# A change to a kernel

A Trainium2 kernel in raw Bass. Each change is traced through the code before it is run; then its result is given, and at the end why.

## The reference

~~~python
import numpy as np
import jax
import jax.numpy as jnp
def _softmax(x, axis=-1):
    return jax.nn.softmax(x, axis=axis)
def _gelu(x):
    return jax.nn.gelu(x, approximate=True)
def _silu(x):
    return jax.nn.silu(x)
def _sigmoid(x):
    return jax.nn.sigmoid(x)
def _layernorm(x, axis=-1, eps=1e-05):
    m = jnp.mean(x, axis=axis, keepdims=True)
    v = jnp.var(x, axis=axis, keepdims=True)
    return (x - m) / jnp.sqrt(v + eps)
def _scatter_add(tgt, idx, src, axis=0):
    return tgt.at[idx].add(src)
def _segment_sum(src, seg, n):
    return jax.ops.segment_sum(src, seg, n)
kernel_name = 'mk_adj_ffn_d1_adj_r2_af7ca8'
def setup_inputs(seed: int=0):
    np.random.seed(seed)
    _w = jnp.asarray
    def _rec_inputs():
        import jax
        import jax.numpy as jnp
        _gk = jax.random.key(seed)
        x = 7.22e-05 + 1 * jax.random.normal(jax.random.fold_in(_gk, 1), (16, 512, 128), jnp.float32)
        _w = (1.0 + jnp.arange(512, dtype=jnp.float32)) ** (-0.5)
        _w = _w / _w.mean()
        _pij = jnp.clip(0.00390625 * _w[:, None] * _w[None, :], 0.0, 1.0)
        _a = jax.random.uniform(jax.random.fold_in(_gk, 2), (16, 512, 512)) < _pij
        adj = _a.astype(jnp.int32)
        return (x, adj)
    x, adj = _rec_inputs()
    def _L0_gnn_setup():
        import jax, jax.numpy as jnp
        import numpy as np
        B, N, IN_F, OUT_F = (32, 512, 128, 128)
        ALPHA = 0.2
        NEG_INF = -9000000000000000.0
        key = jax.random.key(seed)
        k1, k2, k3, k4 = jax.random.split(key, 4)
        h = jax.random.normal(k1, (B, N, IN_F), dtype=jnp.float32)
        adj = jax.random.randint(k2, (B, N, N), 0, 2, dtype=jnp.int32)
        W = jax.random.normal(k3, (OUT_F, IN_F), dtype=jnp.float32) * 0.05
        a = jax.random.normal(k4, (1, 2 * OUT_F), dtype=jnp.float32) * 0.05
        return {'h': h, 'adj': adj, 'W': W, 'a': a}
    _L0_gnn_all = _L0_gnn_setup()
    _L0_gnn_in = {k: v for k, v in _L0_gnn_all.items() if k in ('W', 'a')}
    del _L0_gnn_all
    def _L0_ffn_setup():
        import math
        import jax, jax.numpy as jnp
        import numpy as np
        CAPACITY_FACTOR = 1.25
        TOP_K = 2
        LN_EPS = 1e-05
        def _layer_norm(x, gamma, beta):
            mu = jnp.mean(x, axis=-1, keepdims=True)
            var = jnp.var(x, axis=-1, keepdims=True)
            return (x - mu) * jax.lax.rsqrt(var + LN_EPS) * gamma + beta
        key = jax.random.key(seed)
        ks = jax.random.split(key, 4)
        B, S, D, F, E = (8, 2048, 128, 256, 8)
        x = jax.random.normal(ks[0], (B, S, D), dtype=jnp.float32)
        Wr = jax.random.normal(ks[1], (D, E), dtype=jnp.float32) / np.sqrt(D)
        br = jnp.zeros((E,), jnp.float32)
        W1 = jax.random.normal(ks[2], (E, D, F), dtype=jnp.float32) / np.sqrt(D)
        b1 = jnp.zeros((E, F), jnp.float32)
        W2 = jax.random.normal(ks[3], (E, F, D), dtype=jnp.float32) / np.sqrt(F)
        b2 = jnp.zeros((E, D), jnp.float32)
        gamma = jnp.ones((D,), jnp.float32)
        beta = jnp.zeros((D,), jnp.float32)
        return {'x': x, 'Wr': Wr, 'br': br, 'W1': W1, 'b1': b1, 'W2': W2, 'b2': b2, 'gamma': gamma, 'beta': beta}
    _L0_ffn_all = _L0_ffn_setup()
    _L0_ffn_in = {k: v for k, v in _L0_ffn_all.items() if k in ('Wr', 'br', 'W1', 'b1', 'W2', 'b2', 'gamma', 'beta')}
    del _L0_ffn_all
    return {'x': x, 'adj': adj, 'L0_gnn_W': _L0_gnn_in['W'], 'L0_gnn_a': _L0_gnn_in['a'], 'L0_ffn_Wr': _L0_ffn_in['Wr'], 'L0_ffn_br': _L0_ffn_in['br'], 'L0_ffn_W1': _L0_ffn_in['W1'], 'L0_ffn_b1': _L0_ffn_in['b1'], 'L0_ffn_W2': _L0_ffn_in['W2'], 'L0_ffn_b2': _L0_ffn_in['b2'], 'L0_ffn_gamma': _L0_ffn_in['gamma'], 'L0_ffn_beta': _L0_ffn_in['beta']}
def reference(x, adj, L0_gnn_W, L0_gnn_a, L0_ffn_Wr, L0_ffn_br, L0_ffn_W1, L0_ffn_b1, L0_ffn_W2, L0_ffn_b2, L0_ffn_gamma, L0_ffn_beta):
    import jax
    import jax.numpy as jnp
    def _L0_gnn_ref(h, adj, W, a):
        import jax, jax.numpy as jnp
        import numpy as np
        B, N, IN_F, OUT_F = (32, 512, 128, 128)
        ALPHA = 0.2
        NEG_INF = -9000000000000000.0
        Wh = jnp.einsum('bni,oi->bno', h, W)
        a1 = a[0, :OUT_F]
        a2 = a[0, OUT_F:]
        si = Wh @ a1
        sj = Wh @ a2
        e = jax.nn.leaky_relu(si[:, :, None] + sj[:, None, :], negative_slope=ALPHA)
        attention = jnp.where(adj > 0, e, NEG_INF)
        attention = jax.nn.softmax(attention, axis=-1)
        h_prime = jnp.einsum('bij,bjo->bio', attention, Wh)
        return jax.nn.elu(h_prime)
    def _L0_ffn_ref(x, Wr, br, W1, b1, W2, b2, gamma, beta):
        import math
        import jax, jax.numpy as jnp
        import numpy as np
        CAPACITY_FACTOR = 1.25
        TOP_K = 2
        LN_EPS = 1e-05
        def _layer_norm(x, gamma, beta):
            mu = jnp.mean(x, axis=-1, keepdims=True)
            var = jnp.var(x, axis=-1, keepdims=True)
            return (x - mu) * jax.lax.rsqrt(var + LN_EPS) * gamma + beta
        B, S, D = x.shape
        E = Wr.shape[1]
        N = B * S
        K = TOP_K
        logits = jnp.mean(x, axis=1) @ Wr + br
        routing_weights = jax.nn.softmax(logits, axis=-1)
        capacity = float(math.ceil(N * CAPACITY_FACTOR / E))
        expected_loads = routing_weights.sum(axis=0) * (N / B)
        scale = jnp.where(expected_loads > capacity, capacity / expected_loads, 1.0)
        routing_weights = jax.nn.softmax(routing_weights * scale, axis=-1)
        rw_tok = jnp.broadcast_to(routing_weights[:, None, :], (B, S, E)).reshape(N, E)
        top_w, top_i = jax.lax.top_k(rw_tok, K)
        top_w = jax.nn.softmax(top_w, axis=-1)
        xf = x.reshape(N, D)
        h = jax.nn.gelu(jnp.einsum('nd,edf->enf', xf, W1) + b1[:, None, :], approximate=False)
        y = jnp.einsum('enf,efd->end', h, W2) + b2[:, None, :]
        w_dense = jnp.zeros((N, E), x.dtype).at[jnp.arange(N)[:, None], top_i].add(top_w)
        out = jnp.einsum('ne,end->nd', w_dense, y).reshape(B, S, D)
        out = _layer_norm(out + x, gamma, beta)
        return out
    x = x + _L0_gnn_ref(_layernorm(x, axis=-1), adj, L0_gnn_W, L0_gnn_a)
    x = x + _L0_ffn_ref(_layernorm(x, axis=-1), L0_ffn_Wr, L0_ffn_br, L0_ffn_W1, L0_ffn_b1, L0_ffn_W2, L0_ffn_b2, L0_ffn_gamma, L0_ffn_beta)
    return x
_drawn_inputs = setup_inputs
def setup_inputs(seed=0):
    import zlib
    import numpy as np
    out = dict(_drawn_inputs(seed))
    spreads = {'L0_ffn_br': (0.0, 0.1),
     'L0_ffn_b1': (0.0, 0.381),
     'L0_ffn_b2': (0.0, 0.28),
     'L0_ffn_gamma': (1.0, 0.2),
     'L0_ffn_beta': (0.0, 0.1)}
    factors = {}
    for name, (base, spread) in spreads.items():
        noise = np.random.default_rng([zlib.crc32(name.encode()), seed]).standard_normal(out[name].shape)
        drawn = base * np.exp(spread * noise) if base else spread * noise
        out[name] = jnp.asarray(drawn.astype(out[name].dtype))
    for name, factor in factors.items():
        out[name] = (out[name] * factor).astype(out[name].dtype)
    return out
~~~

## The kernel

This version passes the check below. Parts that the changes do not touch are left out, as marked.

~~~python
from contextlib import ExitStack
import concourse.bass as bass
from concourse import mybir
F32 = mybir.dt.float32
F32R = mybir.dt.float32r
BF16 = mybir.dt.bfloat16
I32 = mybir.dt.int32
U32 = mybir.dt.uint32
ALU = mybir.AluOpType
ACT = mybir.ActivationFunctionType
AX_X = mybir.AxisListType.X
P = 128
# ... lines 13 to 16 left out
TOP_K = 2
def gat_moe_kernel(nc, x, adj, gnn_w, gnn_a, w_router, b_router, w1, b1, w2, b2, gamma, beta, out):
    B, N, D = x.shape
    E, _, F = w1.shape
    T = N // P
    FC = F // P
    KC = TOP_K * FC
# ... lines 24 to 30 left out
    with ExitStack() as ctx:
        def sb(name, shape, dt=F32):
            return ctx.enter_context(nc.sbuf_tensor(name, shape, dt))
        def psum(name, shape, dt=F32):
            return ctx.enter_context(nc.psum_tensor(name, shape, dt))
        def sem(name):
            return ctx.enter_context(nc.semaphore(name))
# ... lines 38 to 43 left out
        idle_in = sb("idle_in", [P, N], BF16)
# ... lines 45 to 82 left out
        wr_sb = sb("wr_sb", [P, E])
        br_sb = sb("br_sb", [B, E])
        b1_sb = sb("b1_sb", [E, F])
        b2_sb = sb("b2_sb", [E, D])
        expert_iota = sb("expert_iota", [B, E])
        r_logit = sb("r_logit", [B, E])
        r_scaled = sb("r_scaled", [B, E])
        r_exp = sb("r_exp", [B, E])
        r_weight = sb("r_weight", [B, E])
        r_scale = sb("r_scale", [B, E])
# ... lines 93 to 95 left out
        top_idx = sb("top_idx", [B, 8], U32)
        top_idxf = sb("top_idxf", [B, 8])
        top_w = sb("top_w", [B, 4])
        onehot = sb("onehot", [B, TOP_K, E])
        w_diag = sb("w_diag", [B, B, TOP_K])
        onehot_t = sb("onehot_t", [E, B, TOP_K])
        w_dense_t = sb("w_dense_t", [E, B])
        top_exp = sb("top_exp", [B, 2])
        r_neg = sb("r_neg", [B, 1])
        gate_bc = sb("gate_bc", [P, B * TOP_K])
# ... lines 106 to 112 stand in the diff
            def early(name, shape, dt=F32):
                return attention.enter_context(nc.sbuf_tensor(name, shape, dt))
# ... lines 115 to 117 left out
            h_exp = early("h_exp", [P, T * D])
            x1_part = early("x1_part", [P, T * D])
# ... lines 120 to 126 stand in the diff
                 for buf in (logit, prob_t) for q in range(T)]
        zs, zn, out_sb, zg = spare[0:2], spare[2:4], spare[4:6], spare[6]
# ... lines 129 to 132 left out
        lt_ps = [banks[:, 4, :], banks[:, 5, :]]
# ... lines 134 to 137 left out
        hid_ps = [banks[:, i, :] for i in range(4)]
# ... lines 139 to 177 left out
        s_x2t_ps = sem("x2_transposed")
        s_x2t = sem("x2t_ready")
        s_rps = sem("router_psum")
        s_rdve = sem("router_vector")
        s_ract = sem("router_scalar")
# ... lines 183 to 198 stand in the diff
        s_hid_ps = sem("hidden_in_psum")
        s_hid = sem("hidden_ready")
# ... lines 201 to 216 left out
        s_store = [sem("out_stored0"), sem("out_stored1")]
        router_steps = {}
# ... lines 219 to 226 stand in the diff
            def load_x(b):
                if b >= 4:
                    sp.wait_ge(s_x[b % 4], 16 * (b // 4))
                sp.dma_start(x_all[:, b, :].rearrange("p (t d) -> p t d", t=T), x_dram[b]).then_inc(s_x[b % 4], 16)
            def load_small():
                sp.dma_start(beta_less_one[:], beta.rearrange("(a d) -> a d", a=1).to_broadcast([P, D])).then_inc(s_gb, 16)
                sp.dma_start(gamma_bc[:], gamma.rearrange("(a d) -> a d", a=1).to_broadcast([P, D])).then_inc(s_gb, 16)
                sp.dma_start(wr_sb[:], w_router).then_inc(s_rw, 16)
                sp.dma_start(br_sb[:], b_router.rearrange("(a e) -> a e", a=1).to_broadcast([B, E])).then_inc(s_rw, 16)
                sp.dma_start(b1_sb[:], b1).then_inc(s_rw, 16)
                sp.dma_start(b2_sb[:], b2).then_inc(s_rw, 16)
            sp.dma_start(gnn_w_sb[:], gnn_w).then_inc(s_gw, 16)
            sp.dma_start(a_src[:], gnn_a[0:1, 0:D].rearrange("a d -> d a")).then_inc(s_gw, 16)
            sp.dma_start(a_dst[:], gnn_a[0:1, D:2 * D].rearrange("a d -> d a")).then_inc(s_gw, 16)
            load_x(0)
            load_x(1)
            sp.wait_ge(s_adj[0], 16)
            load_x(2)
            load_x(3)
            for b in range(4, B):
# ... lines 247 to 262 stand in the diff
                    sp.wait_ge(s_w2, TOP_K * (b - 1))
# ... lines 264 to 280 stand in the diff
                    sp.wait_ge(s_o, b + 1)
                    sp.dma_start(out_dram[b], out_sb[par].rearrange("p (t d) -> p t d", t=T)).then_inc(s_store[par], 16)
            sp.wait_ge(s_o, B - 1)
            sp.dma_start(out_dram[END], out_sb[0].rearrange("p (t d) -> p t d", t=T)).then_inc(s_store[0], 16)
            for t in range(T):
                sp.wait_ge(s_o_last, t + 1)
                sp.dma_start(out_dram[B - 1, :, t, :], out_sb[1][:, t * D:(t + 1) * D]).then_inc(s_out_last, 16)
            sp.wait_ge(s_out_last, 16 * T)
            sp.wait_ge(s_store[0], 16 * (B // 2))
            sp.wait_ge(s_store[1], 16 * (B // 2 - 1))
        @block.gpsimd
        def _(pool):
# ... lines 293 to 297 left out
            nc.gpsimd.iota(expert_iota[:], pattern=[[1, E]], base=0, channel_multiplier=0,
# ... lines 299 to 304 left out
            def norms(b):
                first, second = b < B, 0 <= b - NORM_LAG <= END
# ... lines 307 to 333 left out
            def scale_x2(b):
# ... lines 335 to 338 left out
                for t in range(T):
# ... lines 340 to 350 stand in the diff
                nc.gpsimd.tensor_scalar(veps2[:, pair], mv2[:, pair, 1], LN_EPS, 1.0, ALU.add, ALU.mult).then_inc(s_n2e, 1)
                pool.wait_ge(s_n2e, 1 + 2 * i)
                nc.gpsimd.tensor_tensor(rstd2[:, pair], veps2[:, pair], minus_half[:, pair], ALU.pow).then_inc(s_n2e, 1)
            def step(n):
                if 0 <= n + 3 <= END + NORM_LAG:
                    norms(n + 3)
                if 0 <= n - 2 <= END:
# ... lines 358 to 365 left out
            norms(2)
# ... lines 367 to 374 stand in the diff
            pool.wait_ge(s_gb, 32)
# ... lines 376 to 390 stand in the diff
                if b >= 1:
# ... lines 392 to 400 left out
                nc.gpsimd.tensor_tensor(nb3[par][:], nm3[:], rstd3[par][:], ALU.mult).then_inc(s_pch3, 1)
# ... lines 402 to 407 stand in the diff
            pool.wait_ge(s_pch3, 4 * (B - 1))
# ... lines 409 to 417 left out
        def _(dve):
            nc.vector.memset(idle_in[:], 1.0).then_inc(s_dconst, 1)
# ... lines 420 to 427 left out
            nc.vector.tensor_scalar(gnn_w_centred[:], gnn_w_sb[:], w_mean[:, 0:1], None, ALU.subtract).then_inc(s_centre, 1)
            def stats1(b):
                dve.wait_ge(s_x[b % 4], 16 * (b // 4) + 16)
                if b >= 2:
                    dve.wait_ge(s_norm, 2 * (b - 1))
                for t in range(0, T, 2):
                    nc.vector.bn_stats(bn12[b % 2][:, 0, t:t + 2, :].rearrange("p t k -> p (t k)"),
                                       x_all[:, b, t * D:(t + 2) * D].rearrange("p (t d) -> p d t", t=2)).then_inc(s_bn1, 1)
            def make_mask(b):
                dve.wait_ge(s_adj[b % 2], 16 * (b // 2) + 16)
                nc.vector.tensor_scalar(mask[:], adj_sb[b % 2][:], 0.0, -MASKED, ALU.is_le, ALU.mult).then_inc(s_mask, 1)
            def masked_max(b, t):
                if t == 0:
                    dve.wait_ge(s_mask, b + 1)
                    dve.wait_ge(s_dst, b + 1)
                nc.vector.tensor_tensor_reduce(out=masked_dst[b % 2][:, t, :], in0=mask[:, t, :], in1=dst_ps, scale=1.0,
                                               scalar=-3e38, op0=ALU.add, op1=ALU.max,
                                               accum_out=dst_max[:, t:t + 1]).then_inc(s_md, 1)
            def shift_max(b):
                dve.wait_ge(s_md, T * b + T)
                nc.vector.tensor_tensor(z_max[:], whx[b % 3][:, :, 1], dst_max[:], ALU.add).then_inc(s_shift, 1)
            def shift_row(b):
                dve.wait_ge(s_shift, 4 * b + 1)
                nc.vector.scalar_tensor_tensor(out=row_max[:], in0=z_max[:], scalar=ALPHA, in1=z_max[:], op0=ALU.mult,
                                               op1=ALU.max).then_inc(s_shift, 1)
            def shift_low(b):
                dve.wait_ge(s_shift, 4 * b + 2)
                if b >= 1:
                    dve.wait_ge(s_leaky, T * b)
                nc.vector.scalar_tensor_tensor(out=shift_neg[:], in0=whx[b % 3][:, :, 1], scalar=ALPHA, in1=row_max[:],
                                               op0=ALU.mult, op1=ALU.subtract).then_inc(s_shift, 1)
            def shift_high(b):
                dve.wait_ge(s_shift, 4 * b + 2)
                nc.vector.tensor_tensor(shift_pos[b % 2][:], whx[b % 3][:, :, 1], row_max[:], ALU.subtract).then_inc(s_shift, 1)
            def logits(b, t):
                if t == 0:
                    dve.wait_ge(s_shift, 4 * b + 4)
                dve.wait_ge(s_leaky, T * b + t + 1)
                if b >= 1:
                    dve.wait_ge(s_lt, T * (b - 1) + t + 1)
                nc.vector.scalar_tensor_tensor(out=logit[:, t, :], in0=masked_dst[b % 2][:, t, :],
                                               scalar=shift_pos[b % 2][:, t:t + 1], in1=leaky[:, t, :],
                                               op0=ALU.add, op1=ALU.max).then_inc(s_logit, 1)
            def invert_sums(b):
                if b >= 1:
                    dve.wait_ge(s_hatt, T * b)
                dve.wait_ge(s_av, T * b + T)
                nc.vector.reciprocal(inv_sum[:], av_ps[:, :, D]).then_inc(s_inv, 1)
            def residual_pos(b):
                dve.wait_ge(s_hatt, T * b + T)
                nc.vector.scalar_tensor_tensor(out=x1_part[:], in0=h_att[:].rearrange("p t d -> p (t d)"), scalar=0.0,
                                               in1=x_all[:, b, :], op0=ALU.max, op1=ALU.add).then_inc(s_x1p, 1)
# ... lines 480 to 491 left out
            def scale_x2_last(t):
                tile = slice(t * D, (t + 1) * D)
                dve.wait_ge(s_n2e, 2 + 2 * (t // 2))
                nc.vector.tensor_scalar(x_all[:, B - 1, tile], x1_all[:, B - 1, tile], mv2[:, t, 0:1], rstd2[:, t:t + 1],
                                        ALU.subtract, ALU.mult).then_inc(s_x2e, 1)
            def step(n):
# ... lines 498 to 513 left out
                if 0 <= n - 1 <= END:
                    invert_sums(n - 1)
                if 0 <= n + 1 <= B - 1:
                    masked_max(n + 1, 1)
                if 0 <= n <= B - 1:
                    logits(n, 2)
                if 0 <= n + 1 <= B - 1:
                    masked_max(n + 1, 2)
                if 0 <= n <= B - 1:
                    logits(n, 3)
                if 0 <= n + 1 <= B - 1:
                    masked_max(n + 1, 3)
                if 0 <= n - 1 <= END:
                    residual_pos(n - 1)
                if 0 <= n + 1 <= B - 1:
                    shift_max(n + 1)
                if 0 <= n + 2 <= B - 1:
                    make_mask(n + 2)
                if 0 <= n + 1 <= B - 1:
                    shift_row(n + 1)
            stats1(0)
            stats1(1)
            make_mask(0)
            for t in range(T):
                masked_max(0, t)
            shift_max(0)
# ... lines 540 to 551 stand in the diff
            masked_max(1, 2)
# ... lines 553 to 562 stand in the diff
                    dve.wait_ge(s_hid_ps, KC * (b - 1))
                dve.wait_ge(s_hi, b + 1)
                nc.vector.tensor_tensor(x2t_lo[par][:], x2t_all[:, b, :], x2t_hi[par][:].bitcast(F32),
                                        ALU.subtract).then_inc(s_x2lo, 1)
# ... lines 567 to 572 left out
            def residual_pos_tile(t):
                b, tile = B - 1, slice(t * D, (t + 1) * D)
# ... lines 575 to 577 left out
            def residual_neg_tile(t):
                b, tile = B - 1, slice(t * D, (t + 1) * D)
# ... lines 580 to 583 left out
            def stats_tile(t):
                b, tile = B - 1, slice(t * D, (t + 1) * D)
# ... lines 586 to 641 left out
            link(nc.vector.reciprocal(r_scale[:], r2_ps[0:B, 0:E]))
# ... lines 643 to 645 left out
            nc.vector.max_index(top_idx[:], top_val[:], r_scaled[:]).then_inc(s_idx, 1)
# ... lines 647 to 649 left out
            link(nc.vector.tensor_copy(top_idxf[:], top_idx[:]))
            for k in range(TOP_K):
# ... lines 652 to 656 left out
            link(nc.vector.tensor_scalar(top_w[:, 0:1], top_exp[:, 1:2], 1.0, r_s2[:, 3:4], ALU.subtract, ALU.mult))
            router_steps["difference"] = rc[0]
            dve.wait_ge(s_rps, 4)
            link(nc.vector.tensor_copy(onehot_t[:], r_ps[0:E, 0:TOP_K * B].rearrange("e (k b) -> e b k", k=TOP_K)))
# ... lines 661 to 664 left out
            link(nc.vector.tensor_tensor(top_w[:, 3:4], top_w[:, 2:3], top_w[:, 1:2], ALU.mult))
# ... lines 666 to 671 stand in the diff
            dve.wait_ge(s_rps, 6)
            link(nc.vector.tensor_copy(gate_bc[:], r_ps[:, 64:64 + B * TOP_K]))
            router_steps["spread"] = rc[0]
            link(nc.vector.tensor_tensor(onehot_t[:], onehot_t[:],
                                         gate_bc[0:E].rearrange("e (b k) -> e b k", k=TOP_K), ALU.mult))
            link(nc.vector.tensor_tensor(w_dense_t[:], onehot_t[:, :, 0], onehot_t[:, :, 1], ALU.add))
            router_steps["dense"] = rc[0]
            dve.wait_ge(s_rps, 7)
# ... lines 680 to 687 stand in the diff
            def add_beta(b):
# ... lines 689 to 713 left out
            def scale_gamma(b):
                par = b % 2
                dve.wait_ge(s_zn, T * b + T)
                if b >= 1:
                    dve.wait_ge(s_o, b)
                nc.vector.tensor_tensor(zg.rearrange("p (t d) -> p t d", t=T), zn[par].rearrange("p (t d) -> p t d", t=T),
                                        gamma_bc[:].unsqueeze(1).to_broadcast([P, T, D]), ALU.mult).then_inc(s_zg, 1)
            def finish(b):
                par = b % 2
                if b >= 2:
                    dve.wait_ge(s_store[par], 16 * (b // 2))
                dve.wait_ge(s_zg, b + 1)
                dve.wait_ge(s_x1b, b + 1)
                nc.vector.tensor_tensor(out_sb[par], zg, x1_all[:, b, :], ALU.add).then_inc(s_o, 1)
            dve.wait_ge(s_gb, 32)
            dve.wait_ge(s_x2, T * END)
# ... lines 730 to 737 stand in the diff
            add_b2(1)
            def step2(n):
# ... lines 740 to 745 left out
                if 0 <= n + 3 <= B - 1:
# ... lines 747 to 752 stand in the diff
                    scale_gamma(n - 1)
                if 0 <= n - 1 <= END - 1:
                    finish(n - 1)
            for n in range(B - 2):
                step2(n)
            def gamma_tile(t):
                par, tile = 1, slice(t * D, (t + 1) * D)
                nc.vector.scalar_tensor_tensor(out=zn[par][:, tile], in0=last_y_ps[t], scalar=mv3[par][:, t, 0:1],
                                               in1=gamma_bc[:], op0=ALU.subtract, op1=ALU.mult).then_inc(s_zg_last, 1)
            def out_tile(t):
                b, par, tile = B - 1, 1, slice(t * D, (t + 1) * D)
# ... lines 764 to 771 left out
            def last_stats(t):
                b, par = B - 1, (B - 1) % 2
                if t == 0:
                    dve.wait_ge(s_mv3, T * (B - 1))
                    dve.wait_ge(s_pch3, 4 * (b - 1))
                dve.wait_ge(s_y_last, t + 1)
# ... lines 778 to 791 stand in the diff
            gamma_tile(1)
            finish(END)
            last_stats(2)
# ... lines 795 to 797 left out
            last_stats(3)
# ... lines 799 to 804 left out
        def _(act):
            def copy_xnt(b):
                act.wait_ge(s_xt_ps, b + 1)
                if b >= 1:
                    act.wait_ge(s_wh_ps, b)
                nc.scalar.copy(xnt[:], tr_ps).then_inc(s_xt, 1)
            def copy_wh(b):
                act.wait_ge(s_wh_ps, b + 1)
                if b < 3:
                    act.wait_ge(s_dconst, 5)
                else:
                    act.wait_ge(s_av, T * (b - 2))
                    act.wait_ge(s_shift, 4 * (b - 2))
                act.wait_ge(s_norm, 2 * b + 2)
                for t in range(T):
                    nc.scalar.activation(whx[b % 3][:, t, 0:D + 2], wh_ps[:, t, 0:D + 2], ACT.Copy,
                                         scale=rstd12[b % 4][:, 0, t:t + 1]).then_inc(s_wh, 1)
            def leaky_part(b, t):
                if t == 0:
                    act.wait_ge(s_shift, 4 * b + 3)
                if b >= 1:
                    act.wait_ge(s_logit, T * (b - 1) + t + 1)
                nc.scalar.activation(leaky[:, t, :], masked_dst[b % 2][:, t, :], ACT.Identity,
                                     bias=shift_neg[:, t:t + 1], scale=ALPHA).then_inc(s_leaky, 1)
# ... lines 829 to 852 left out
            def probs(b, t):
                act.wait_ge(s_lt, T * b + t + 1)
                if b >= 1:
                    act.wait_ge(s_av, T * (b - 1) + t + 1)
                nc.scalar.activation(prob_t[:, t, :], lt_ps[t % 2], ACT.Exp).then_inc(s_prob, 1)
            def copy_x2t(b):
                act.wait_ge(s_x2t_ps, b + 1)
                nc.scalar.activation(x2t_all[:, b, :], tr_ps, ACT.Copy, accum_out=x2_sum[:, b:b + 1]).then_inc(s_x2t, 1)
            def scale_x2_before_last():
                b, c = END, END + NORM_LAG
                act.wait_ge(s_x1, b + 1)
                act.wait_ge(s_n2, 2 * b + 2)
                for t in range(T):
# ... lines 866 to 875 stand in the diff
                if 0 <= n <= B - 1:
                    probs(n, 1)
                if 0 <= n - 1 <= END:
                    exp_h(n - 1)
                if 0 <= n + 2 <= B - 1:
                    copy_wh(n + 2)
                if 0 <= n <= B - 1:
                    probs(n, 2)
                if 0 <= n <= B - 1:
                    probs(n, 3)
                if 0 <= n + 1 <= B - 1:
                    leaky_part(n + 1, 0)
                if 0 <= n + 1 <= B - 1:
                    leaky_part(n + 1, 1)
                if 0 <= n - 2 <= END:
                    copy_x2t(n - 2)
                if 0 <= n + 1 <= B - 1:
                    leaky_part(n + 1, 2)
                if 0 <= n + 1 <= B - 1:
                    leaky_part(n + 1, 3)
                if 0 <= n + 3 <= B - 1:
                    copy_xnt(n + 3)
                if 0 <= n + 1 <= B - 1:
                    probs(n + 1, 0)
            def split_hi(b):
                par = b % 2
                if b >= 2:
                    act.wait_ge(s_hid_ps, KC * (b - 1))
                nc.scalar.copy(x2t_hi[par][:], x2t_all[:, b, :]).then_inc(s_hi, 1)
            copy_xnt(0)
            act.wait_ge(s_prep_ps, 1)
            nc.scalar.copy(wh_weights[:], dst_ps[:, 0:D + 2]).then_inc(s_prep, 1)
            copy_wh(0)
            copy_xnt(1)
            copy_wh(1)
            for t in range(T):
# ... lines 912 to 921 stand in the diff
            probs(B - 1, 2)
# ... lines 923 to 931 stand in the diff
            split_hi(0)
# ... lines 933 to 935 left out
                                 accum_out=r_s1[:, 2:3]).then_inc(s_ract, 1)
# ... lines 937 to 945 stand in the diff
            nc.scalar.activation(top_exp[:], top_val[:, 0:TOP_K], ACT.Exp, bias=r_neg[:]).then_inc(s_ract, 1)
# ... lines 947 to 950 left out
            def norm_z(b):
# ... lines 952 to 955 left out
                for t in range(T):
                    tile = slice(t * D, (t + 1) * D)
                    nc.scalar.activation(zn[par][:, tile], zs[par][:, tile], ACT.Identity, bias=nb3[par][:, t:t + 1],
                                         scale=rstd3[par][:, t:t + 1]).then_inc(s_zn, 1)
            def apply_gelu(b):
                par = b % 2
                if b >= 2:
                    act.wait_ge(s_y, b - 1)
# ... lines 964 to 971 stand in the diff
                if b >= 2:
                    act.wait_ge(s_y, b - 1)
                for k in range(TOP_K):
                    nc.scalar.activation(w2s[par][:, k], w2r[par][:, k], ACT.Copy,
                                         scale=gate_bc[:, b * TOP_K + k:b * TOP_K + k + 1]).then_inc(s_w2, 1)
            act.wait_ge(s_rdve, router_steps["selected"])
            apply_gelu(0)
# ... lines 979 to 987 stand in the diff
                    scale_w2(n + 1)
                if 0 <= n - 1 <= END - 1:
# ... lines 990 to 998 stand in the diff
            def keep_busy(times):
                for _ in range(times):
                    nc.tensor.matmul(lt_ps[0], idle_in[:, 0:P], idle_in[:], start=True, stop=True)
            def transpose_x(b):
                if b >= 5:
                    pe.wait_ge(s_x2t, b - 4)
                if b >= 1:
# ... lines 1006 to 1010 left out
            def project(b):
                pe.wait_ge(s_xt, b + 1)
                if b >= 1:
                    pe.wait_ge(s_wh, T * b)
                for t in range(T):
                    last = nc.tensor.matmul(wh_ps[:, t, 0:D + 2], xnt[:, t * P:(t + 1) * P], wh_weights[:],
                                            start=True, stop=True)
                last.then_inc(s_wh_ps, 1)
# ... lines 1019 to 1026 left out
            def transpose_x2(b):
                if b == B - 1:
                    pe.wait_ge(s_x2e, T)
                elif b == END:
# ... lines 1031 to 1038 left out
                last.then_inc(s_x2t_ps, 1)
# ... lines 1040 to 1086 left out
            keep_busy(8)
# ... lines 1088 to 1096 left out
            project(0)
            keep_busy(5)
            spread_dst(0)
            transpose_x(1)
            keep_busy(2)
            project(1)
# ... lines 1103 to 1112 stand in the diff
            attend(0, 1)
            spread_dst(2)
# ... lines 1115 to 1127 left out
            def stay_warm(times):
                for _ in range(times):
                    nc.tensor.matmul(lt_ps[0], mask[:, 0, 0:P], mask[:, 1, :], start=True, stop=True)
            transpose_x2(B - 3)
            stay_warm(WARM[0])
            transpose_x2(B - 2)
            stay_warm(WARM[1])
# ... lines 1135 to 1143 left out
            nc.tensor.matmul(r_ps[0:B, 0:E], x2_sum[:], wr_sb[:], start=True, stop=True).then_inc(s_rps, 1)
            transpose_x2(B - 1)
            stay_warm(WARM[2])
            pe.wait_ge(s_rdve, router_steps["weighted"])
            nc.tensor.matmul(r2_ps[0:B, 0:E], ones[0:B, 0:B], r_weight[:], start=True, stop=True).then_inc(s_rps, 1)
            stay_warm(WARM[3])
            pe.wait_ge(s_rdve, router_steps["onehot"])
            for k in range(TOP_K):
                last = nc.tensor.transpose(r_ps[0:E, 16 * k:16 * k + B], onehot[:, k, :], ident[0:B, 0:B])
            last.then_inc(s_rps, 1)
            def select_b1():
                pe.wait_ge(s_rdve, router_steps["transposed"])
                oh = onehot_t[:].rearrange("e b k -> e (b k)")
                for c in range(FC):
                    last = nc.tensor.matmul(r2_ps[:, 64 + c * B * TOP_K:64 + (c + 1) * B * TOP_K],
                                            b1_sb[:, c * P:(c + 1) * P], oh, start=True, stop=True)
                last.then_inc(s_rps, 1)
            def spread_gates():
                pe.wait_ge(s_rdve, router_steps["gated"])
                nc.tensor.matmul(r_ps[:, 64:64 + B * TOP_K], ones[0:B, :], w_diag[:].rearrange("b c k -> b (c k)"),
                                 start=True, stop=True).then_inc(s_rps, 1)
# ... lines 1165 to 1190 stand in the diff
                pe.wait_ge(s_w2, TOP_K * b + TOP_K)
                if b >= 2:
                    pe.wait_ge(s_z, b - 1)
                for t in range(T):
                    for kc in range(KC):
                        last = nc.tensor.matmul(y_ps[par][:, t * D:(t + 1) * D], hidden[par][:, kc, t * P:(t + 1) * P],
                                                w2s[par][:, kc // FC, kc % FC, :], start=(kc == 0), stop=(kc == KC - 1))
# ... lines 1198 to 1200 left out
            def last_out_part():
# ... lines 1202 to 1207 left out
                pe.wait_ge(s_hid, KC * b + 1)
                last_residual(3)
                pe.wait_ge(s_w2, TOP_K * b + TOP_K)
                pe.wait_ge(s_hid, KC * b + KC)
                for t in range(T):
                    for kc in range(KC):
                        last = nc.tensor.matmul(last_y_ps[t], hidden[par][:, kc, t * P:(t + 1) * P],
# ... lines 1215 to 1230 stand in the diff
_OUTS = [((16, 512, 128), 'float32')]
def kernel(**inputs):
# ... lines 1233 to 1242 left out
    for i, (shape, dtype) in enumerate(_OUTS):
# ... lines 1244 to 1248 left out
~~~

## The check

Each version is built for the chip and then run in the instruction-level simulator with its race detector on. The run must end, and the outputs must be finite and agree with the reference within bounds. A version can fail by a data race, a semaphore race, a deadlock, NaN or inf, wrong values, a read of memory that it has not written, or a refusal by the build. The simulator fills memory that was never written with NaN and refuses most reads of bytes that still belong to an earlier tile. The race detector takes semaphore waits and drains, with what follows from them, as order. Queue order serves between TensorE's matmuls and transposes, except in the row-tile case below; on another engine it does not order a compute instruction's write after an earlier compute instruction's read, whatever the distance. It also counts as data races, when nothing orders them, two engines on one PSUM bank and 32-partition quadrant, reads included; two matmuls from different row tiles of one tiling mode into one bank and quadrant; and two Pool instructions in which different Q7 cores both read or both write the same 16 partitions, the cores being counted from each operand's start partition. A wait on an engine's compute instruction covers its earlier compute instructions. Most reads of SBUF or PSUM bytes last written under another tensor's name are refused, padding included.

## Change 1, to the kernel above

~~~diff
--- before.py
+++ after.py
@@ -106,7 +106,8 @@
         b1_sel = sb("b1_sel", [P, FC, B * TOP_K])
         b2_rows = sb("b2_rows", [B, D])
         b2_spread = nc.dram_tensor("b2_spread", [B, D], F32, kind="Internal")
-        w1_parts = sb("w1_parts", [P, E, 2, F], F32R)
+        w1_all = sb("w1_all", [P, E, F])
+        w1_raw = [sb(f"w1_raw{i}", [P, TOP_K, F]) for i in range(3)]
         w2r = [sb(f"w2r{i}", [P, TOP_K, FC, D]) for i in range(2)]
         w2s = [sb(f"w2s{i}", [P, TOP_K, FC, D]) for i in range(2)]
         with ExitStack() as attention:
@@ -120,7 +121,7 @@
         b2_mix = sb("b2_mix", [P, B, D])
         x2t_hi = [sb(f"x2t_hi{i}", [P, N], F32R) for i in range(2)]
         x2t_lo = [sb(f"x2t_lo{i}", [P, N], F32R) for i in range(2)]
-        w1_pair = [sb(f"w1_pair{i}", [P, TOP_K, 2, F], F32R) for i in range(2)]
+        w1_pair = [sb(f"w1_pair{i}", [P, TOP_K, 2, F], F32R) for i in range(3)]
         masked_dst = [masked_even, masked_odd]
         hidden = [masked_even, leaky]
         spare = [buf[:].rearrange("p t (u n) -> p (t u) n", u=N // P)[:, q * T:(q + 1) * T, :].rearrange("p t d -> p (t d)")
@@ -183,16 +184,16 @@
         s_idx = sem("top_idx_ready")
         s_b2_row = sem("b2_rows_ready")
         s_b2_out = sem("b2_rows_spread")
-        s_b2mix = [sem("b2_mix_loaded0"), sem("b2_mix_loaded1")]
+        s_b2mix = [sem(f"b2_mix_loaded{i}") for i in range(3)]
         s_n2e = sem("norm2_end_chain")
-        s_pick = [sem("first_w1_copied0"), sem("first_w1_copied1")]
+        s_pick = sem("first_w1_copied")
         s_x1b = sem("x1b_ready")
         s_x2e = sem("x2_last_tiles")
         s_x2f = sem("x2_before_last_ready")
         s_w1raw = sem("w1_raw_loaded")
         s_w1hi = sem("w1_high_parts_ready")
         s_w1lo = sem("w1_low_parts_ready")
-        s_w1 = [sem("w1_loaded0"), sem("w1_loaded1")]
+        s_w1 = [sem(f"w1_loaded{i}") for i in range(3)]
         s_w2r = [sem("w2_loaded0"), sem("w2_loaded1")]
         s_hi = sem("x2t_high_part_ready")
         s_x2lo = sem("x2t_low_part_ready")
@@ -219,8 +220,8 @@
         END = B - 2
         NORM_LAG = 5
         PAIRS = T // 2
-        WARM = (6, 2, 2, 7)
-        B2_FIRST = 4
+        WARM = (11, 3, 2, 7)
+        B2_PARTS = (0, 2, 5, B)
         block = ctx.enter_context(nc.Block())
         @block.sync
         def _(sp):
@@ -247,16 +248,15 @@
                 sp.wait_ge(s_mask, b - 3)
                 load_x(b)
                 if b == 5:
-                    sp.dma_start(w1_parts[:, :, 1, :].bitcast(F32), w1.rearrange("e p f -> p e f")).then_inc(s_w1raw, 16)
+                    sp.dma_start(w1_all[:], w1.rearrange("e p f -> p e f")).then_inc(s_w1raw, 16)
                 if b == 7:
                     load_small()
             def load_w1(b):
-                par = b % 2
-                if b >= 2:
-                    sp.wait_ge(s_hid_ps, KC * (b - 1))
+                if b >= 3:
+                    sp.wait_ge(s_w1lo, b - 2)
                 for k in range(TOP_K):
                     e = sp.value_load(top_idx[b:b + 1, k:k + 1], min_val=0, max_val=E - 1)
-                    sp.dma_start(w1_pair[par][:, k].bitcast(F32), w1_parts[:, e].bitcast(F32)).then_inc(s_w1[par], 16)
+                    sp.dma_start(w1_raw[b % 3][:, k, :], w1[e]).then_inc(s_w1[b % 3], 16)
             def load_w2(b):
                 par = b % 2
                 if b >= 2:
@@ -264,17 +264,15 @@
                 for k in range(TOP_K):
                     e = sp.value_load(top_idx[b:b + 1, k:k + 1], min_val=0, max_val=E - 1)
                     sp.dma_start(w2r[par][:, k, :, :], w2[e].rearrange("(c p) d -> p c d", p=P)).then_inc(s_w2r[par], 16)
-            sp.wait_ge(s_w1lo, 4)
-            sp.wait_ge(s_x2t_ps, B)
             sp.wait_ge(s_idx, 1)
             load_w1(1)
             load_w2(0)
+            load_w1(2)
             load_w2(1)
-            load_w1(2)
-            load_w2(2)
             for n in range(B):
-                if 1 <= n < B - 2:
-                    load_w1(n + 2)
+                if n + 3 < B:
+                    load_w1(n + 3)
+                if n + 2 < B:
                     load_w2(n + 2)
                 if n >= 2:
                     b, par = n - 2, n % 2
@@ -340,11 +338,6 @@
                     tile = slice(t * D, (t + 1) * D)
                     nc.gpsimd.tensor_scalar(x_all[:, b, tile], x1_all[:, b, tile], rstd12[c % 4][:, 1, t:t + 1],
                                             nb2[c % 2][:, t:t + 1], ALU.mult, ALU.add).then_inc(s_x2, 1)
-            def split_w1_lo(part):
-                es = slice(part * E // 4, (part + 1) * E // 4)
-                pool.wait_ge(s_w1hi, part + 1)
-                nc.gpsimd.tensor_tensor(w1_parts[:, es, 1, :], w1_parts[:, es, 1, :].bitcast(F32),
-                                        w1_parts[:, es, 0, :].bitcast(F32), ALU.subtract).then_inc(s_w1lo, 1)
             def norm2_last_pair(i):
                 pair = slice(2 * i, 2 * i + 2)
                 pool.wait_ge(s_mv2, 2 * i + 2)
@@ -367,8 +360,6 @@
             load_adj(3)
             for n in range(B):
                 step(n)
-                if 5 <= n < 9:
-                    split_w1_lo(n - 5)
             norms(END + NORM_LAG)
             for i in range(PAIRS):
                 norm2_last_pair(i)
@@ -376,15 +367,19 @@
             nc.gpsimd.tensor_scalar(beta_less_one[:], beta_less_one[:], -1.0, 1.0, ALU.add, ALU.mult).then_inc(s_const, 1)
             pool.wait_ge(s_const, 4)
             pool.wait_ge(s_idx, 1)
-            e = pool.value_load(top_idx[0:1, 1:2], min_val=0, max_val=E - 1)
-            pool.wait_ge(s_w1lo, 4)
-            nc.gpsimd.tensor_copy(w1_pair[0][:, 1], w1_parts[:, e]).then_inc(s_pick[1], 1)
+            pool.wait_ge(s_w1raw, 16)
+            for k in range(TOP_K):
+                e = pool.value_load(top_idx[0:1, k:k + 1], min_val=0, max_val=E - 1)
+                nc.gpsimd.tensor_copy(w1_raw[0][:, k, :], w1_all[:, e]).then_inc(s_pick, 1)
             pool.wait_ge(s_b2_row, 1)
             nc.gpsimd.dma_start(b2_spread[:, :], b2_rows[:]).then_inc(s_b2_out, 16)
             pool.wait_ge(s_b2_out, 16)
-            for i, part in enumerate((slice(0, B2_FIRST), slice(B2_FIRST, B))):
+            def load_b2(i):
+                part = slice(B2_PARTS[i], B2_PARTS[i + 1])
                 nc.gpsimd.dma_start(b2_mix[:, part, :], b2_spread[part, :].rearrange("(a b) d -> a b d", a=1).to_broadcast(
                     [P, part.stop - part.start, D])).then_inc(s_b2mix[i], 16)
+            load_b2(0)
+            load_b2(1)
             def norm3(b):
                 par = b % 2
                 base = 4 * b
@@ -402,6 +397,8 @@
             def step2(n):
                 if 0 <= n <= B - 1:
                     norm3(n)
+                if n == 0:
+                    load_b2(2)
             for n in range(B - 1):
                 step2(n)
             b, par = B - 1, (B - 1) % 2
@@ -540,12 +537,10 @@
             shift_row(0)
             shift_low(0)
             shift_high(0)
+            stats1(2)
             make_mask(1)
-            stats1(2)
-            stats1(3)
-            stats1(4)
+            logits(0, 0)
             masked_max(1, 0)
-            logits(0, 0)
             logits(0, 1)
             masked_max(1, 1)
             logits(0, 2)
@@ -553,10 +548,36 @@
             logits(0, 3)
             masked_max(1, 3)
             shift_max(1)
+            stats1(3)
+            shift_row(1)
+            shift_low(1)
+            shift_high(1)
             make_mask(2)
-            shift_row(1)
-            for n in range(1, B):
+            stats1(4)
+            stats1(5)
+            masked_max(2, 0)
+            logits(1, 0)
+            logits(1, 1)
+            invert_sums(0)
+            masked_max(2, 1)
+            logits(1, 2)
+            masked_max(2, 2)
+            logits(1, 3)
+            masked_max(2, 3)
+            residual_pos(0)
+            shift_max(2)
+            make_mask(3)
+            shift_row(2)
+            for n in range(2, B):
                 step(n)
+            def split_w1_lo(b):
+                if b == 0:
+                    dve.wait_ge(s_pick, TOP_K)
+                if b >= 3:
+                    dve.wait_ge(s_hid_ps, KC * (b - 2))
+                dve.wait_ge(s_w1hi, b + TOP_K)
+                nc.vector.tensor_tensor(w1_pair[b % 3][:, :, 1, :], w1_raw[b % 3][:],
+                                        w1_pair[b % 3][:, :, 0, :].bitcast(F32), ALU.subtract).then_inc(s_w1lo, 1)
             def split_x2t_lo(b):
                 par = b % 2
                 if b >= 2:
@@ -666,6 +687,7 @@
             for k in range(TOP_K):
                 link(nc.vector.tensor_scalar(w_diag[:, :, k], ident[0:B, 0:B], top_w[:, 2 + k:3 + k], None, ALU.mult))
             router_steps["gated"] = rc[0]
+            split_w1_lo(0)
             dve.wait_ge(s_rps, 5)
             link(nc.vector.tensor_copy(b1_sel[:], r2_ps[:, 64:64 + FC * B * TOP_K].rearrange("p (c n) -> p c n", c=FC)))
             router_steps["selected"] = rc[0]
@@ -680,8 +702,8 @@
             nc.vector.tensor_copy(b2_rows[:], r2_ps[0:B, 128:128 + D]).then_inc(s_b2_row, 1)
             def add_b2(b):
                 par = b % 2
-                if b == B2_FIRST:
-                    dve.wait_ge(s_b2mix[1], 16)
+                if b in B2_PARTS[1:3]:
+                    dve.wait_ge(s_b2mix[B2_PARTS.index(b)], 16)
                 nc.vector.tensor_tensor(x_all[:, b, :].rearrange("p (t d) -> p t d", t=T),
                                         x_all[:, b, :].rearrange("p (t d) -> p t d", t=T),
                                         b2_mix[:, b, :].unsqueeze(1).to_broadcast([P, T, D]), ALU.add).then_inc(s_x2b, 1)
@@ -730,8 +752,10 @@
             dve.wait_ge(s_x2f, T)
             dve.wait_ge(s_const, 4)
             add_beta(0)
+            split_w1_lo(1)
             add_beta(1)
             split_x2t_lo(2)
+            split_w1_lo(2)
             dve.wait_ge(s_b2mix[0], 16)
             dve.wait_ge(s_x2t_ps, B)
             add_b2(0)
@@ -747,6 +771,8 @@
                     split_x2t_lo(n + 3)
                 if 0 <= n <= B - 1:
                     aggregate3(n)
+                if 0 <= n + 3 <= B - 1:
+                    split_w1_lo(n + 3)
                 if 0 <= n + 2 <= B - 1:
                     add_b2(n + 2)
                 if 0 <= n - 1 <= END - 1:
@@ -778,14 +804,14 @@
                 nc.vector.bn_stats(bn3[:, t, :], last_y_ps[t]).then_inc(s_bn3_last, 1)
                 dve.wait_ge(s_bn3_last, t + 1)
                 nc.vector.bn_aggr(mv3[par][:, t, :], bn3[:, t, :]).then_inc(s_mv3_last, 1)
+            scale_gamma(END - 1)
+            finish(END - 1)
             sum_z(END)
             stats3(END)
             aggregate3(END)
-            scale_gamma(END - 1)
-            finish(END - 1)
             last_stats(0)
+            last_stats(1)
             scale_gamma(END)
-            last_stats(1)
             dve.wait_ge(s_zg, END)
             dve.wait_ge(s_mv3_last, 2)
             gamma_tile(0)
@@ -866,10 +892,6 @@
                     tile = slice(t * D, (t + 1) * D)
                     nc.scalar.activation(x_all[:, b, tile], x1_all[:, b, tile], ACT.Identity, bias=nb2[c % 2][:, t:t + 1],
                                          scale=rstd12[c % 4][:, 1, t:t + 1]).then_inc(s_x2f, 1)
-            def split_w1_hi(part):
-                es = slice(part * E // 4, (part + 1) * E // 4)
-                act.wait_ge(s_w1raw, 16)
-                nc.scalar.copy(w1_parts[:, es, 0, :], w1_parts[:, es, 1, :].bitcast(F32)).then_inc(s_w1hi, 1)
             def step(n):
                 if 0 <= n - 1 <= END:
                     normalize(n - 1)
@@ -912,10 +934,16 @@
                 leaky_part(0, t)
             copy_xnt(2)
             probs(0, 0)
-            for n in range(B - 1):
+            copy_wh(2)
+            probs(0, 1)
+            probs(0, 2)
+            probs(0, 3)
+            for t in range(T):
+                leaky_part(1, t)
+            copy_xnt(3)
+            probs(1, 0)
+            for n in range(1, B - 1):
                 step(n)
-                if 4 <= n < 8:
-                    split_w1_hi(n - 4)
             normalize(B - 2)
             probs(B - 1, 1)
             exp_h(B - 2)
@@ -923,9 +951,9 @@
             probs(B - 1, 3)
             last_normalize(0)
             last_normalize(1)
-            copy_x2t(B - 3)
             last_normalize(2)
             last_normalize(3)
+            copy_x2t(B - 3)
             scale_x2_before_last()
             copy_x2t(B - 2)
             act.wait_ge(s_logit, T * B)
@@ -937,9 +965,10 @@
             act.wait_ge(s_x2t_ps, B)
             nc.scalar.copy(x2t_all[:, B - 1, :], tr_ps).then_inc(s_x2t, 1)
             act.wait_ge(s_idx, 1)
-            e = act.value_load(top_idx[0:1, 0:1], min_val=0, max_val=E - 1)
-            act.wait_ge(s_w1lo, 4)
-            nc.scalar.copy(w1_pair[0][:, 0], w1_parts[:, e]).then_inc(s_pick[0], 1)
+            act.wait_ge(s_w1raw, 16)
+            for k in range(TOP_K):
+                e = act.value_load(top_idx[0:1, k:k + 1], min_val=0, max_val=E - 1)
+                nc.scalar.copy(w1_pair[0][:, k, 0, :], w1_all[:, e]).then_inc(s_w1hi, 1)
             act.wait_ge(s_rdve, router_steps["rescaled"])
             nc.scalar.activation(r_exp[:], r_scaled[:], ACT.Exp, bias=r_neg[:],
                                  accum_out=r_s2[:, 2:3]).then_inc(s_ract, 1)
@@ -964,8 +993,15 @@
                 for kc in range(KC):
                     k, c = kc // FC, kc % FC
                     act.wait_ge(s_hid_ps, KC * b + kc + 1)
+                    if b == 0 and kc == KC - 1:
+                        split_w1_hi(1)
                     nc.scalar.activation(hidden[par][:, kc, :], hid_ps[kc], ACT.Gelu,
                                          bias=b1_sel[:, c, b * TOP_K + k:b * TOP_K + k + 1]).then_inc(s_hid, 1)
+            def split_w1_hi(b):
+                act.wait_ge(s_w1[b % 3], 32 * (b // 3) + (32 if b % 3 else 0))
+                if b >= 3:
+                    act.wait_ge(s_hid_ps, KC * (b - 2))
+                nc.scalar.copy(w1_pair[b % 3][:, :, 0, :], w1_raw[b % 3][:]).then_inc(s_w1hi, 1)
             def scale_w2(b):
                 par = b % 2
                 act.wait_ge(s_w2r[par], 32 * (b // 2) + 32)
@@ -979,9 +1015,12 @@
             split_hi(2)
             act.wait_ge(s_rdve, router_steps["spread"])
             scale_w2(0)
+            split_w1_hi(2)
             def step2(n):
                 if 0 <= n + 1 <= B - 1:
                     apply_gelu(n + 1)
+                if 0 <= n + 3 <= B - 1:
+                    split_w1_hi(n + 3)
                 if 0 <= n + 3 <= B - 1:
                     split_hi(n + 3)
                 if 0 <= n + 1 <= B - 1:
@@ -990,9 +1029,9 @@
                     norm_z(n - 1)
             for n in range(B - 2):
                 step2(n)
+            apply_gelu(B - 1)
             scale_w2(B - 1)
             norm_z(END - 1)
-            apply_gelu(B - 1)
             norm_z(END)
         @block.tensor
         def _(pe):
@@ -1103,10 +1142,11 @@
             keep_busy(5)
             spread_dst(1)
             transpose_x(2)
-            keep_busy(8)
+            keep_busy(5)
             transpose_logits(0, 0)
+            keep_busy(3)
+            project(2)
             transpose_logits(0, 1)
-            project(2)
             transpose_logits(0, 2)
             attend(0, 0)
             transpose_logits(0, 3)
@@ -1165,26 +1205,36 @@
             def mix_b2():
                 pe.wait_ge(s_rdve, router_steps["dense"])
                 nc.tensor.matmul(r2_ps[0:B, 128:128 + D], w_dense_t[:], b2_sb[:], start=True, stop=True).then_inc(s_rps, 1)
-            def hidden_part(b, between=(None,) * KC):
-                par = b % 2
-                first = b == 0
-                if not first:
-                    pe.wait_ge(s_w1[par], 32 * (b // 2) + 32 * par)
+            def early_hidden_part(b, between=(None,) * KC):
                 pe.wait_ge(s_x2lo, b + 1)
                 for kc in range(KC):
-                    k, c = kc // FC, kc % FC
-                    if first and c == 0:
-                        pe.wait_ge(s_pick[k], 1)
+                    k, columns = kc // FC, slice(kc % FC * P, (kc % FC + 1) * P)
+                    pe.wait_ge(s_w1hi, k + 1 if b == 0 else b + TOP_K)
                     if b >= 1:
                         pe.wait_ge(s_hid, KC * (b - 1) + kc + 1)
+                    hi = w1_pair[b][:, k, 0, columns]
+                    nc.tensor.matmul(hid_ps[kc], hi, x2t_hi[b][:], start=True, stop=False)
+                    nc.tensor.matmul(hid_ps[kc], hi, x2t_lo[b][:], start=False, stop=False)
+                    if between[kc] is not None:
+                        between[kc]()
+                pe.wait_ge(s_w1lo, b + 1)
+                for kc in range(KC):
+                    k, columns = kc // FC, slice(kc % FC * P, (kc % FC + 1) * P)
+                    nc.tensor.matmul(hid_ps[kc], w1_pair[b][:, k, 1, columns], x2t_hi[b][:], start=False,
+                                     stop=True).then_inc(s_hid_ps, 1)
+            def hidden_part(b):
+                par = b % 2
+                pe.wait_ge(s_x2lo, b + 1)
+                pe.wait_ge(s_w1lo, b + 1)
+                for kc in range(KC):
+                    k, c = kc // FC, kc % FC
+                    pe.wait_ge(s_hid, KC * (b - 1) + kc + 1)
                     columns = slice(c * P, (c + 1) * P)
-                    hi, lo = w1_pair[par][:, k, 0, columns], w1_pair[par][:, k, 1, columns]
+                    hi, lo = w1_pair[b % 3][:, k, 0, columns], w1_pair[b % 3][:, k, 1, columns]
                     nc.tensor.matmul(hid_ps[kc], lo, x2t_hi[par][:], start=True, stop=False)
                     nc.tensor.matmul(hid_ps[kc], hi, x2t_lo[par][:], start=False, stop=False)
                     nc.tensor.matmul(hid_ps[kc], hi, x2t_hi[par][:], start=False,
                                      stop=True).then_inc(s_hid_ps, 1)
-                    if between[kc] is not None:
-                        between[kc]()
             def out_part(b):
                 par = b % 2
                 pe.wait_ge(s_hid, KC * b + KC)
@@ -1215,16 +1265,18 @@
                                                 w2s[par][:, kc // FC, kc % FC, :], start=False, stop=(kc == KC - 1))
                     last.then_inc(s_y_last, 1)
             pe.wait_ge(s_x2t, B)
-            hidden_part(0, (select_b1, spread_gates, mix_b2, None))
+            early_hidden_part(0, (select_b1, spread_gates, mix_b2, None))
             def step2(n):
-                if 0 <= n + 1 <= B - 1:
+                if n == 0:
+                    early_hidden_part(1)
+                else:
                     hidden_part(n + 1)
                 if 0 <= n <= B - 1:
                     out_part(n)
             for n in range(B - 2):
                 step2(n)
+            hidden_part(B - 1)
             out_part(B - 2)
-            hidden_part(B - 1)
             last_out_part()
 _INS = ['x', 'adj', 'L0_gnn_W', 'L0_gnn_a', 'L0_ffn_Wr', 'L0_ffn_br', 'L0_ffn_W1', 'L0_ffn_b1', 'L0_ffn_W2', 'L0_ffn_b2',
         'L0_ffn_gamma', 'L0_ffn_beta']
~~~

### Trace

1. Hunks in diff order.
- Buffers: `w1_parts` gives way to `w1_all` [P,E,F] and three `w1_raw`; `w1_pair` goes from 2 to 3.
- Semaphores: `s_b2mix` and `s_w1` get three entries, and `s_pick` becomes one.
- Constants: `WARM`, `B2_PARTS`.
- SP: loads `w1_all`; `load_w1` fetches `w1[e]` from DRAM into `w1_raw[b % 3]`; the waits on `s_w1lo` 4 and `s_x2t_ps` B go.
- Pool: `split_w1_lo` goes; two copies fill `w1_raw[0]`; `load_b2` runs in three parts.
- DVE: prologue reordered and step 1 unrolled; `split_w1_lo(b)` added; tail reordered.
- ACT: `split_w1_hi(b)`; step 0 unrolled; `w1_pair[0]` high parts copied; tail reordered.
- PE: in the prologue, `keep_busy(5)`, `transpose_logits(0, 0)`, `keep_busy(3)`, `project(2)`; then `early_hidden_part`, `hidden_part`, and the tail order.

2. Space. Old: `w1_parts` 8*2*256*4 = 16384 B and `w1_pair` 2*4096 = 8192 B, together 24576. New: 8192 + 3*2048 + 3*4096 = 26624. The growth is 2048 B. Other allocations are left out, so the total cannot be formed.

3. Does the `s_w1` arithmetic hold? Entry 1 gets batches 1, 4, 7, 10, 13. The wait for b=1 is 32 and for b=4 is 64. Entry 0 gets 3, 6, 9, 12, 15: the wait for b=3 is 32*1+0 = 32, and for b=15 it is 160 after five loads. Could two loads in flight share an entry? `load_w1(b)` waits `s_w1lo` at b-2, so the low split of b-3 is done. That split waited `s_w1hi` at (b-3)+2, and that high split waited for the full count of load b-3. The Trainium skill (DMA page) says only the full count means the data landed, and here only the full count is used. No overlap.

4. Is `w1_raw[0]` safe for batch 0? Pool increments `s_pick` twice and DVE waits `s_pick` at `TOP_K`. ACT fills `w1_pair[0]` from `w1_all` behind `s_w1raw` 16 and brings `s_w1hi` to 2, which `split_w1_lo(0)` awaits. `load_w1(3)` overwrites `w1_raw[0]` behind `s_w1lo` 1. The removed SP waits protected transfers into overlaid `w1_pair`; `w1_raw` is allocated before the attention stack, so nothing older shares its bytes.

5. Reuse of `w1_pair[b % 3]`. Both splits for b>=3 wait `s_hid_ps` at `KC * (b - 2)`. For b=3 that is 4, all of batch 0's closing matmuls. For b=15 it is 52, batches 0 to 12. The counts match.

6. `early_hidden_part(0)`. Up to three groups stay open in banks 0 to 2, one per bank, while `select_b1`, `spread_gates` and `mix_b2` write `r_ps` and `r2_ps`. Their banks are left out. PE waits `s_w1hi` 1, then 2; `mix_b2` needs "dense", which follows DVE's `split_w1_lo(0)`, which needs `s_pick` 2 and `s_w1hi` 2. Pool's picks come before its `s_b2_row` wait, and ACT's copies come before its "rescaled" wait. No cycle. In `apply_gelu(0)` the inner `split_w1_hi(1)` comes after `s_hid_ps` 4 and needs only `s_w1[1]` 32, which SP has issued. `early_hidden_part(1)` needs `s_w1hi` 3 and `s_hid` 1 to 4, all reachable.

7. DVE prologue. `stats1(5)` waits `s_norm` 8, so norms 0 to 3; `norms(3)` is in Pool's `step(0)` and needs stats of batch 3, issued earlier on DVE. `shift_low(1)` waits `s_leaky` 4, from ACT's `leaky_part(0, t)`. `masked_max(2, 0)` writes `masked_dst[0]`; `logits(0, 3)` precedes it, and its readers on ACT are covered by that leaky wait. Whether DVE's own read-then-write is ordered: `shift_max(1)` does not wait `s_logit`, and a direct wait before `masked_max(2, 0)` is not printed. `logits(1, 0)` waits `s_leaky` 5, but comes later. `leaky_part(1, 0)` waits `s_logit` 1 only. The same distance occurs in the left-out lines of `step`, so this stays open.

8. ACT prologue. After `probs(0, 0)` comes `copy_wh(2)`, which waits `s_wh_ps` 3 from `project(2)`. PE issues `project(2)` before `transpose_logits(0, 1)`, and `project(2)` needs `s_xt` 3 from `copy_xnt(2)`, earlier on ACT. This does not deadlock.

9. PE prologue, one bank at a time. `probs(0, 0)` is `nc.scalar.activation(prob_t[:, t, :], lt_ps[t % 2], ACT.Exp)` behind `act.wait_ge(s_lt, T * b + t + 1)`, so at b=0, t=0 it reads `lt_ps[0]` = `banks[:, 4, :]` once `s_lt` is 1. The body of `transpose_logits` is left out, yet this reader fixes where its t=0 output lies. Right behind it on PE stands the new `keep_busy(3)`, whose body is `nc.tensor.matmul(lt_ps[0], idle_in[:, 0:P], idle_in[:], start=True, stop=True)`: a whole-bank write to bank 4 with no wait. Is there anything that holds it until ACT has read? `s_prob` is raised only after the read, and no `s_prob` wait stands between the transpose and `keep_busy(3)`. The next PE wait, in `project(2)`, is after those matmuls.

10. Before the change, `keep_busy(8)` stood wholly ahead of `transpose_logits(0, 0)`, so queue order on TensorE let the transposes overwrite the filler. Now the filler comes last. ACT's wait on `s_lt` 1 covers the transposes and not the three later matmuls. PE write and ACT read of bank 4, all quadrants, are unordered. The Trainium skill's PSUM page names a TensorE write against a ScalarE read in one bank and quadrant as a collision. The data would also be lost: `idle_in` is 1.0 everywhere, so a filler result is 128, and its exponential overflows fp32 to inf.

11. Remaining places. `load_b2(2)` is awaited through `s_b2mix[2]` at b=5, and part 1 at b=2; both indices agree with `B2_PARTS`. The larger `WARM` counts filler into `lt_ps[0]` after the last batch's transposes; the lines between are partly left out. PE's tail `hidden_part(15)` before `out_part(14)` waits `s_hid` up to 60, from `apply_gelu(14)`, and ACT's `apply_gelu(15)` waits `s_y` 14 from `out_part(13)`. Both are reachable.

12. Weighing. The weight pipeline's counts hold. The fault is in the warm-up filler: three matmuls into bank 4 between the transpose of tile 0 and its reader, with no wait on any schedule. It comes very early, in batch 0. Overflow or wrong values could follow from it, but the unordered pair itself exists regardless of timing. The forecast is a data race reported on `lt_ps[0]`.

Verdict before the run: it fails with a data race (chance of passing: 4 in 100).

### Result

The version produced NaN or inf.

~~~text
NonfiniteError: dt.float32@banks_set+2048:[[4096, 128], [1, 512]]_acted has 65536 nonfinite elements, 100%
~~~

## Trying a fix

Steps 9 and 10 found this: offset 2048 is 4 times 512, so bank 4, `lt_ps[0]`; all 65536 elements, 128 by 512, hold overflowed exponentials of the filler's 128. The three matmuls of `keep_busy(3)` must precede `transpose_logits(0, 0)`.

~~~diff
--- before.py
+++ after.py
@@ -1143,7 +1143,6 @@
             spread_dst(1)
             transpose_x(2)
-            keep_busy(5)
+            keep_busy(8)
             transpose_logits(0, 0)
-            keep_busy(3)
             project(2)
             transpose_logits(0, 1)
~~~

All eight filler matmuls again precede the transposes in TensorE queue order, so `probs(0, 0)` reads logits behind `s_lt` 1 and nothing unawaited follows in bank 4. `project(2)` stays ahead of tile 1, where it feeds the earlier `copy_wh(2)`. No count or space changes. The run stopped in batch 0, so a later fault in the new weight pipeline or the reordered tails could have been hidden; the printed counts agree, which leaves a pass likely. Chance of passing: 83 in 100.

The patched version passed the check.

The pass bears out steps 9 and 10; the patched version was not run on a chip. It cures the fault, giving up the filler between tile 0 and `project(2)`. "must precede" is too strong: a wait for the Exp would also do. "The run stopped in batch 0" is inferred; the message names no batch. "nothing unawaited follows in bank 4" rests on the left-out body of `transpose_logits`.

## Why change 1 failed

The deciding rule comes from the code: a matmul with `start=True` replaces what the elements of its output hold, here the whole bank, and a wait on the transpose's semaphore covers nothing that PE issues after it. Before change 1, `keep_busy(8)` stood ahead of the transposes, and queue order on TensorE protected the logits.

A chip would be harmed too (not run): by the Trainium skill's PSUM page, a TensorE write and a ScalarE read of one bank and quadrant at the same time raise `PSUM_COLLISION` and the read mostly returns wrong data; a later read finds 128.

The trace in hindsight. Steps 9 and 10 found the cause and computed 128 and the overflow. Step 12 went wrong in the symptom: "The forecast is a data race reported on `lt_ps[0]`". It assumed that the detector speaks before the value check, although the stated check fails on NaN or inf as well and step 10 had given the reader inf. The missing order is real, but it was not what the run reported.

Step 7 left `masked_max(2, 0)` after the logits reads open. Printed code closes it: `shift_row(1)` has `dve.wait_ge(s_shift, 4 * b + 1)`, that is 5, met by `shift_max(1)`, which DVE issues after `logits(0, 3)`. A wait on a compute instruction covers its engine's earlier compute instructions. The "only" in step 7's "waits `s_logit` 1 only" passes over a printed wait: at t = 0, `leaky_part(1, 0)` also has `act.wait_ge(s_shift, 4 * b + 3)`, that is 7. The trace named no definite second fault, and the patched version showed none in the check.

To carry over. When warm-up matmuls are moved, check that their target bank holds no result still to be read by another engine, and compute what the reader would get from the filler: if that overflows, a nonfinite report can come in place of a race report.
